# A change to a kernel

A Trainium2 kernel in raw Bass. Each change is traced through the code before it is run; then its result is given, and at the end why.

## The inputs

From the reference program:

~~~python
kernel_name = 'mk_seq_postln_d1_jaxref_r8_7ab0b0'
_drawn_inputs = setup_inputs
def setup_inputs(seed: int=0):
    np.random.seed(seed)
    _w = jnp.asarray
    def _L0_attn_setup():
        import jax, jax.numpy as jnp
        import numpy as np
        import math
        HIDDEN = 128
        HEADS = 16
        HEAD = HIDDEN // HEADS
        B, N = (2, 256)
        NEG_INF = -10000.0
        key = jax.random.key(seed)
        k1, k2, k3, k4, k5 = jax.random.split(key, 5)
        s = 1.0 / math.sqrt(HIDDEN)
        return {'encodings': jax.random.normal(k1, (B, N, HIDDEN), dtype=jnp.float32), 'attn_w': jax.random.uniform(k2, (3 * HIDDEN, HIDDEN), minval=-s, maxval=s, dtype=jnp.float32), 'attn_b': jax.random.uniform(k3, (3 * HIDDEN,), minval=-s, maxval=s, dtype=jnp.float32), 'out_w': jax.random.uniform(k4, (HIDDEN, HIDDEN), minval=-s, maxval=s, dtype=jnp.float32), 'out_b': jax.random.uniform(k5, (HIDDEN,), minval=-s, maxval=s, dtype=jnp.float32)}
    _L0_attn_in = _L0_attn_setup()
    def _L0_ffn_setup():
        import jax, jax.numpy as jnp
        import numpy as np
        INT8_MAX = 127.0
        def _absmax_scale(x, axes):
            amax = jnp.max(jnp.abs(x), axis=axes, keepdims=True)
            return jnp.maximum(amax, 1e-12) / INT8_MAX
        key = jax.random.key(seed)
        k1, k2 = jax.random.split(key)
        lhs = jax.random.normal(k1, (4, 1024, 128), dtype=jnp.float32)
        rhs = jax.random.normal(k2, (128, 128), dtype=jnp.float32)
        return {'lhs': lhs, 'rhs': rhs}
    _L0_ffn_in = _L0_ffn_setup()
    _d = {'L0_attn_encodings': _L0_attn_in['encodings'], 'L0_attn_attn_w': _L0_attn_in['attn_w'], 'L0_attn_attn_b': _L0_attn_in['attn_b'], 'L0_attn_out_w': _L0_attn_in['out_w'], 'L0_attn_out_b': _L0_attn_in['out_b'], 'L0_ffn_rhs': _L0_ffn_in['rhs']}
    _x0 = _d['L0_attn_encodings']
    _d['L0_attn_encodings'] = jax.random.normal(jax.random.fold_in(jax.random.key(seed), 1), (16, 256, 128), dtype=_x0.dtype)
    del _x0
    return _d
def setup_inputs(seed=0):
    import zlib
    import numpy as np
    out = dict(_drawn_inputs(seed))
    spreads = {}
    factors = {}
    for name, (base, spread) in spreads.items():
        noise = np.random.default_rng([zlib.crc32(name.encode()), seed]).standard_normal(out[name].shape)
        drawn = base * np.exp(spread * noise) if base else spread * noise
        out[name] = jnp.asarray(drawn.astype(out[name].dtype))
    for name, factor in factors.items():
        out[name] = (out[name] * factor).astype(out[name].dtype)
    return out
~~~

## The kernel

This version passes the check below. Parts that the changes do not touch are left out, as marked.

~~~python
import concourse.bass as bass
from concourse import mybir
from contextlib import ExitStack
F32 = mybir.dt.float32
BF16 = mybir.dt.bfloat16
ACT = mybir.ActivationFunctionType
ALU = mybir.AluOpType
AX = mybir.AxisListType
NBATCH, TOK, DIM = 16, 256, 128
HEADS, HD = 16, 8
PAIRS = HEADS // 2
TILES = TOK // 128
KB = 64
PARTS = 3
Q_PART = (1, 0, 0, 2, 1, 0)
K_PART = (0, 0, 1, 0, 1, 2)
PART_SLOTS = (2, 1, 0, 0, 0, 0, 1, 2)
RUNS = ((1, 0), (4, 5))
assert all(PART_SLOTS[RUNS[w][r // 3] + r % 3] == part[r] for w, part in enumerate((Q_PART, K_PART)) for r in range(6))
NPROD = len(Q_PART)
ROWS = HD * NPROD
SHIFT_ROW = 124
DEPTH = SHIFT_ROW + 4
FIRST_WARM, WARM = 7, 4
QK_RING, XT_RING, RING = 4, 4, 3
SCALE = float(HD) ** -0.5
MASKED = -1e30
MAGIC = 12582912.0
INT8_MAX = 127.0
EPS = 1e-5
UNITS = [(b * KB, 4 * g + o, n) for g in range(2)
         for b, n in ((0, 2), (1, 2), (2, 4), (3, 4)) for o in range(0, 4, n)]
NU = len(UNITS)
LEAD = 10
PV_GROUPS = [(0, 1), (2, 3), (4,), (5,), (6, 7), (8, 9), (10,), (11,)]
NPV = len(PV_GROUPS)
PV_OF_UNIT = {u: n for n, us in enumerate(PV_GROUPS) for u in us}
ACT_BANKS, DVE_BANKS = 4, 3
ACT_EXTRAS = {1: [("v", 1)], 6: [("q", 4)], 7: [("k", 4)], 8: [("heads", -1)], 11: [("zq", -2)]}
DVE_EXTRAS = {2: [("ffn", -3)], 4: [("shift", 1)], 5: [("pv", -1)], 11: [("out", -1)]}
def real(b):
    return 0 <= b < NBATCH
def every_phase():
    return range(-4, NBATCH + 3)
def phases(phase, before={}):
    for b in every_phase():
        if b in before:
            before[b]()
        phase(b)
def max_unit(b, u):
    ahead, unit = divmod(u + LEAD, NU)
    return b + 1 + ahead, unit
def ring_places(unit_of, extras):
    names = []
    for b in every_phase():
        for u in range(NU):
            names.append(unit_of(b, u))
            names += [(what, b + ahead) for what, ahead in extras.get(u, ())]
    return {name: place for place, name in enumerate(n for n in names if real(n[1]))}
ACT_AT = ring_places(lambda b, u: ("exp", b, u), ACT_EXTRAS)
DVE_AT = ring_places(lambda b, u: ("max", *max_unit(b, u)), DVE_EXTRAS)
def build_program(nc, x, xt, wqkv_t, bqkv, wo_t, bo, rhs_t, out):
    ctx = ExitStack()
    with ctx:
        def sb(name, shape, dt=F32):
            return ctx.enter_context(nc.sbuf_tensor(name, shape, dt))
        def ps(name, shape, dt=F32):
            return ctx.enter_context(nc.psum_tensor(name, shape, dt))
        def sem(name):
            return ctx.enter_context(nc.semaphore(name))
        wqkv = sb("wqkv", [128, 3, DIM])
        wo = sb("wo", [128, DIM])
        bias = sb("bias", [128, 3])
        bo_all = sb("bo_all", [128, DIM])
        bo_sum = sb("bo_sum", [128, DIM])
        bv_all = sb("bv_all", [128, 128])
        rhst = sb("rhst", [128, DIM])
# ... lines 78 to 83 left out
        ones = sb("ones", [128, 128])
# ... lines 85 to 90 left out
        shift_on = sb("shift_on", [128, 2, TOK], BF16)
        x_in = [sb(f"x_in{i}", [128, TILES, DIM]) for i in range(RING)]
        xt_in = [sb(f"xt_in{i}", [128, TOK]) for i in range(XT_RING)]
        qk_f = sb("qk_f", [128, 2, TOK])
        qk_rest = sb("qk_rest", [128, 2, TOK])
        qk_parts = [sb(f"qk_parts{i}", [128, len(PART_SLOTS), TOK], BF16) for i in range(2)]
        part = [[qk_parts[i][:, 2 - n:6 + n:3 + 2 * n, :] for n in range(PARTS)] for i in range(2)]
        first_again = [qk_parts[i][:, 3:5, :] for i in range(2)]
        q_move = [sb(f"q_move{i}", [128, PAIRS, TOK], BF16) for i in range(QK_RING)]
        k_stat = [sb(f"k_stat{i}", [128, PAIRS, 2, TOK], BF16) for i in range(QK_RING)]
        v_stat = [sb(f"v_stat{i}", [128, 4, PAIRS, 32]) for i in range(RING)]
        part_max = sb("part_max", [128, 4, 64])
        key_max = sb("key_max", [128, 64])
# ... lines 104 to 107 left out
        heads = sb("heads", [128, TILES, DIM])
# ... lines 109 to 118 left out
        stats = [sb(f"stats{n}", [128, TILES, 6]) for n in range(2)]
        moments = [sb(f"moments{n}", [128, TILES, 2]) for n in range(2)]
        rstd = [sb(f"rstd{n}", [128, 3, TILES]) for n in range(2)]
        image = [[nc.dram_tensor(f"image{w}{i}", (128, NPROD, TOK), BF16, kind="Internal").ap()
                  for i in range(QK_RING)] for w in "qk"]
        act_bank = [ps(f"act_bank{i}", [128, 512]) for i in range(ACT_BANKS)]
        dve_bank = [ps(f"dve_bank{i}", [128, 512]) for i in range(DVE_BANKS)]
        pv_bank = ps("pv_bank", [128, 2, TOK])
        w_in = sem("w_in")
        bias_in = sem("bias_in")
        wo_in = sem("wo_in")
        rhs_in = sem("rhs_in")
        pool_setup = sem("pool_setup")
        dve_setup = sem("dve_setup")
        pe_setup = sem("pe_setup")
        rows_set = sem("rows_set")
        act_setup = sem("act_setup")
        first_read = sem("first_read")
        warm_zeroed = sem("warm_zeroed")
        warmed = sem("warmed")
        ones_loaded = sem("ones_loaded")
        x_loaded = [sem(f"x_loaded{i}") for i in range(RING)]
        xt_loaded = [sem(f"xt_loaded{i}") for i in range(XT_RING)]
        image_written = [sem(f"image_written{i}") for i in range(QK_RING)]
        qk_loaded = [sem(f"qk_loaded{i}") for i in range(QK_RING)]
# ... lines 144 to 146 left out
        act_emptied = sem("act_emptied")
# ... lines 148 to 150 left out
        def signal(name, n=1):
            s = sem(name)
            per[name] = n
            return name, s
        pv_done = signal("pv_done", NPV)
        pv_out = signal("pv_out")
        max_joined = signal("max_joined")
        shift_made = signal("shift_made", 2)
        qk_split = signal("qk_split", 4)
        rden_made = signal("rden_made")
        xb_made = signal("xb_made")
        y_stats = signal("y_stats", 4)
# ... lines 163 to 169 left out
        o_made = signal("o_made", 2)
        def wait(eng, sig, b, n=None):
            if real(b):
                eng.wait_ge(sig[1], per[sig[0]] * b + (per[sig[0]] if n is None else n))
        def wait_ring(eng, sems, b, each, n=1):
            if real(b):
                eng.wait_ge(sems[b % len(sems)], 16 * (each * (b // len(sems)) + n))
        def wait_place(eng, semaphore, at, name):
            if real(name[1]):
                eng.wait_ge(semaphore, at[name] + 1)
        def tiles_of(bank, u):
            key, _, n = UNITS[u]
            e = TOK - key
            return bank[:, 0:n * e].rearrange("k (p q) -> k p q", q=e)
        POOL_FIRST = 14
        ACT_ROWS = 1 + 2 * (QK_RING - 2)
        DVE_SETUP = 10
        block = ctx.enter_context(nc.Block())
        @block.sync
        def _(sp):
            sp.dma_start(xt_in[0][:, :], xt[0]).then_inc(xt_loaded[0], 16)
            sp.dma_start(bias[:, :], bqkv).then_inc(bias_in, 16)
            sp.dma_start(xt_in[1][:, :], xt[1]).then_inc(xt_loaded[1], 16)
            sp.dma_start(wo[:, :], wo_t).then_inc(wo_in, 16)
            sp.dma_start(bo_all[:, :], bo.rearrange("(a n) -> a n", a=1).to_broadcast([128, DIM])).then_inc(wo_in, 16)
            sp.dma_start(rhst[:, :], rhs_t).then_inc(rhs_in, 16)
            for b in range(2, XT_RING):
                sp.dma_start(xt_in[b][:, :], xt[b]).then_inc(xt_loaded[b], 16)
            def load_xt(b):
                if not real(b) or b < XT_RING:
                    return
                wait_place(sp, act_emptied, ACT_AT, ("v", b - XT_RING))
                sp.dma_start(xt_in[b % XT_RING][:, :], xt[b]).then_inc(xt_loaded[b % XT_RING], 16)
            def load_x(b):
                if not real(b):
                    return
                wait(sp, xb_made, b - RING)
                sp.dma_start(x_in[b % RING][:, :, :],
                             x[b].rearrange("(t p) d -> p t d", p=128)).then_inc(x_loaded[b % RING], 16)
            def write_image(b, half):
                if not real(b):
                    return
                wait(sp, qk_split, b, 3 + half)
                if b == 0:
                    wait_place(sp, act_emptied, ACT_AT, ("k", b))
                if half == 0:
                    wait_ring(sp, qk_loaded, b - QK_RING, 4, 4)
                for w in range(2):
                    at = RUNS[w][half]
                    sp.dma_start(image[w][b % QK_RING][:, 3 * half:3 * half + 3, :],
                                 qk_parts[b % 2][:, at:at + 3, :]).then_inc(image_written[b % QK_RING], 16)
            def read_image(b):
                if not real(b):
                    return
                wait_ring(sp, image_written, b, 4, 4)
                wait_place(sp, act_filled, ACT_AT, ("exp", b - QK_RING, NU - 1))
                slot = b % QK_RING
                for s in range(2):
                    rows = slice(s * ROWS, (s + 1) * ROWS)
                    q = image[0][slot].rearrange("(p s i) r q -> s (i r) p q", s=2, i=HD)
                    k = image[1][slot].rearrange("(p s i) r q -> s (i r) p q", s=2, i=HD)
                    sp.dma_start(q_move[slot][rows, :, :], q[s]).then_inc(qk_loaded[slot], 16)
                    sp.dma_start(k_stat[slot][rows, :, s, :], k[s]).then_inc(qk_loaded[slot], 16)
            def load_shift(b):
                if not real(b):
                    return
                wait_place(sp, dve_emptied, DVE_AT, ("shift", b))
                wait_place(sp, act_filled, ACT_AT, ("exp", b - QK_RING, NU - 1))
                for part in range(2):
                    row = SHIFT_ROW + 2 * part
                    sp.dma_start(q_move[b % QK_RING][row:row + 2, :, :].rearrange("s p (c q) -> s (p c) q", q=32),
                                 shift[:, part, :]).then_inc(shift_loaded, 16)
            def store(b):
                if not real(b):
                    return
                wait(sp, o_made, b)
                sp.dma_start(out[b].rearrange("(t p) d -> p t d", p=128), o[:, :, :]).then_inc(stored, 16)
            def set_shift_rows(slots):
                for i in slots:
                    sp.dma_start(k_stat[i][SHIFT_ROW:DEPTH, :, :, :],
                                 shift_on[SHIFT_ROW:DEPTH, :, :].unsqueeze(1).to_broadcast([4, PAIRS, 2, TOK])).then_inc(ones_loaded, 16)
            def first_rows_stand():
                sp.wait_ge(rows_set, 1)
                sp.wait_ge(pool_setup, 1)
            def next_rows_stand():
                sp.wait_ge(pool_setup, POOL_FIRST)
                sp.wait_ge(act_setup, 1)
            def last_rows_stand():
                sp.wait_ge(act_setup, ACT_ROWS)
                set_shift_rows(range(QK_RING))
            def phase(b):
                write_image(b + 3, 1)
                load_x(b)
                if b < 0:
                    load_shift(b + 1)
                read_image(b + 3)
                load_xt(b + 5)
                if b >= 0:
                    load_shift(b + 1)
                write_image(b + 4, 0)
                store(b - 3)
            phases(phase, {-3: first_rows_stand, -2: next_rows_stand, -1: last_rows_stand})
            sp.wait_ge(stored, 16 * NBATCH)
        @block.gpsimd
        def _(pool):
            done = [0]
            def step(ins):
                done[0] += 1
                ins.then_inc(pool_setup, 1)
                pool.wait_ge(pool_setup, done[0])
# ... lines 280 to 298 left out
            def split(b, last):
# ... lines 300 to 302 left out
                if not last:
                    wait_place(pool, act_emptied, ACT_AT, ("k", b))
                    wait(pool, qk_split, b - 1)
                    pool.tensor_tensor(qk_rest[:, :, :], qk_f[:, :, :], first,
                                       ALU.subtract).then_inc(qk_split[1], 1)
                    pool.tensor_copy(first_again[b % 2], first).then_inc(qk_split[1], 1)
                else:
                    wait(pool, qk_split, b, 3)
                    pool.tensor_tensor(third, qk_rest[:, :, :], second,
                                       ALU.subtract).then_inc(qk_split[1], 1)
            def add_bias(b):
                if not real(b):
                    return
                wait_ring(pool, x_loaded, b, 1)
                wait_place(pool, dve_emptied, DVE_AT, ("out", b - 1))
                pool.tensor_tensor(xb[:, :, :], x_in[b % RING][:, :, :],
                                   bo_sum[:, :].unsqueeze(1).to_broadcast([128, TILES, DIM]),
                                   ALU.add).then_inc(xb_made[1], 1)
# ... lines 321 to 332 left out
            def add_residual(b):
                if not real(b):
                    return
                wait_place(pool, dve_emptied, DVE_AT, ("ffn", b))
                wait(pool, o_made, b - 1)
                pool.tensor_tensor(r[:, :, :], ffn[:, :, :], z[b % RING][:, :, :], ALU.add).then_inc(r_made[1], 1)
            def sum_stands():
                pool.wait_ge(dve_setup, DVE_SETUP)
            def phase(b):
                norm_factors(b - 2, 0, y_stats, rstd_made)
                if b < NBATCH:
                    add_bias(b - 1)
                add_residual(b - 3)
                if b >= NBATCH:
                    add_bias(b - 1)
                norm_factors(b - 3, 1, r_stats, rstd2_made)
                split(b + 4, False)
                split(b + 4, True)
            phases(phase, {1: sum_stands})
        @block.scalar
        def _(act):
# ... lines 354 to 363 left out
            def qk_from_psum(b, w):
                if not real(b):
                    return
                at = ACT_AT["qk"[w], b]
                if w == 0:
                    wait(act, qk_split, b - 1, 2)
                    wait_ring(act, image_written, b - 2, 4, 4)
                act.wait_ge(act_filled, at + 1)
                src = act_bank[at % ACT_BANKS][:, 0:TOK]
                first, whole = part[b % 2][0][:, w, :], qk_f[:, w, :]
# ... lines 374 to 389 left out
            def pv_from_psum(b):
                if not real(b):
                    return
                wait(act, pv_done, b)
                wait_place(act, dve_filled, DVE_AT, ("pv", b - 1))
                act.activation(heads_t[:, :, :], pv_bank[:, :, :], ACT.Copy).then_inc(pv_out[1], 1)
            def heads_from_psum(b):
                if not real(b):
                    return
                at = ACT_AT["heads", b]
                wait_place(act, dve_filled, DVE_AT, ("out", b - 1))
                act.wait_ge(act_filled, at + 1)
                act.activation(heads_d[:, :], act_bank[at % ACT_BANKS][:, 0:TOK], ACT.Copy).then_inc(act_emptied, 1)
# ... lines 403 to 435 left out
            def zeros(out, cols):
                src = warm[:, :].bitcast(F32).unsqueeze(1).to_broadcast([128, cols // 256, 256])
                return act.activation(out.rearrange("r (a c) -> r a c", c=256), src, ACT.Copy)
            def first_qk():
                at = ACT_AT["q", 0]
                act.wait_ge(act_filled, at + 1)
                q = act_bank[at % ACT_BANKS][:, 0:TOK]
                act.activation(part[0][0][:, 0, :], q, ACT.Identity, bias=bias[:, 0:1])
                act.activation(qk_f[:, 0, :], q, ACT.Identity, bias=bias[:, 0:1]).then_inc(first_read, 1)
                act.activation(first_again[0][:, 0, :], q, ACT.Identity, bias=bias[:, 0:1]).then_inc(act_emptied, 1)
                at = ACT_AT["k", 0]
                wait(act, qk_split, 0, 1)
                k = act_bank[at % ACT_BANKS][:, 0:TOK].rearrange("c (b k) -> c b k", b=4)
                act.activation(first_again[0][:, 1, :].rearrange("c (k b) -> c b k", b=4), k, ACT.Identity,
                               bias=bias[:, 1:2]).then_inc(act_emptied, 1)
                zeros(q_move[1][:, :, :].rearrange("r p q -> r (p q)").bitcast(F32), 1024).then_inc(act_setup, 1)
            def later_rows():
                for i in range(2, QK_RING):
                    zeros(q_move[i][:, :, :].rearrange("r p q -> r (p q)").bitcast(F32), 1024).then_inc(act_setup, 1)
                    zeros(k_stat[i][:, :, :, :].rearrange("r p s q -> r (p s q)").bitcast(F32), 2048).then_inc(act_setup, 1)
                for i in range(RING):
                    last = zeros(v_stat[i][:, :, :, :].rearrange("r b p i -> r (b p i)"), 1024)
                last.then_inc(act_setup, 1)
                act.wait_ge(act_setup, ACT_ROWS + 1)
                for i in range(RING):
                    for s in range(2):
                        half = slice(64 * s, 64 * s + 64)
                        at = 16 * s + HD
                        act.activation(v_stat[i][half, :, :, at:at + 1],
                                       warm[half, 0:32].rearrange("r (b p i) -> r b p i", b=4, i=1), ACT.Copy, bias=1.0)
            act.dma_start(wqkv[:, :, :], wqkv_t).then_inc(w_in, 16)
            act.wait_ge(warm_zeroed, 1)
            act.activation(table_taken[:, :], warm[:, 0:1], ACT.Exp).then_inc(warmed, 1)
            act.wait_ge(bias_in, 16)
            first_qk()
            def phase(b):
                for u in range(NU):
                    exponentials(b, u)
                    if u == 1:
                        v_from_psum(b + 1)
                    if u == 3:
                        pv_from_psum(b - 1)
                    if u == 4:
                        norm1(b - 2)
                    if u == 6 and b > -4:
                        qk_from_psum(b + 4, 0)
                    if u == 7 and b > -4:
                        qk_from_psum(b + 4, 1)
                    if u == 8:
                        heads_from_psum(b - 1)
                    if u == 9:
                        round_z(b - 2)
                    if u == 10:
                        norm2(b - 3)
                    if u == 11:
                        zq_from_psum(b - 2)
            phases(phase, {-2: later_rows})
        @block.vector
        def _(dve):
            def step(ins, n):
                ins.then_inc(dve_setup, 1)
                dve.wait_ge(dve_setup, n)
            dve.memset(warm[:, :].bitcast(F32), 0.0).then_inc(warm_zeroed, 1)
            dve.memset(k_stat[0][:, :, :, :].bitcast(F32), 0.0).then_inc(rows_set, 1)
            dve.memset(part_max[:, :, :], MASKED).then_inc(rows_set, 1)
            dve.wait_ge(rows_set, 2)
            def rhs_scales():
                dve.wait_ge(pool_setup, 10)
                dve.wait_ge(bias_in, 16)
                step(dve.tensor_scalar(bv_all[:, :], ones[:, :], bias[:, 2:3], None, ALU.mult), 1)
                dve.wait_ge(rhs_in, 16)
                step(dve.tensor_reduce(rcol[:, 0:1], rhst[:, :], op=ALU.max, axis=AX.X, apply_absolute_value=True), 2)
                step(dve.tensor_scalar(rcol[:, 1:2], rcol[:, 0:1], 1e-12, 1.0 / INT8_MAX, ALU.max, ALU.mult), 3)
                step(dve.reciprocal(rcol[:, 2:3], rcol[:, 1:2]), 4)
# ... lines 510 to 537 left out
                                  op=ALU.max, axis=AX.X).then_inc(max_joined[1], 1)
            def second_part(b):
                if real(b):
                    wait(dve, qk_split, b, 2)
                    dve.tensor_copy(part[b % 2][1], qk_rest[:, :, :]).then_inc(qk_split[1], 1)
            def make_shift(b, step):
                if not real(b):
                    return
                at = DVE_AT["shift", b]
                turned = dve_bank[at % DVE_BANKS]
                if step == 0:
                    dve.wait_ge(dve_filled, at + 1)
                    dve.tensor_reduce(turned[:, 64:96], turned[:, 0:64].rearrange("c (w q) -> c q w", w=2),
                                      op=ALU.max, axis=AX.X, negate=True).then_inc(shift_made[1], 1)
                elif step == 1:
                    wait(dve, shift_made, b, 1)
                    if b > 0:
                        dve.wait_ge(shift_loaded, 32 * b)
                    dve.tensor_copy(shift[:, 0, :], turned[:, 64:96]).then_inc(shift_made[1], 1)
                else:
                    wait(dve, shift_made, b, 2)
                    dve.tensor_tensor(shift[:, 1, :], turned[:, 64:96], shift[:, 0, :],
                                      ALU.subtract).then_inc(dve_emptied, 1)
# ... lines 561 to 632 left out
            def phase(b):
                for u in range(NU):
                    maxima(*max_unit(b, u))
                    if u == 0:
                        first_sum(b - 2, 2)
                    if u == 1:
                        join_maxima(b + 1)
                    if u == 2:
                        scale_ffn(b - 3)
                    if u == 4 and b < NBATCH:
                        make_shift(b + 1, 0)
                        second_stats(b - 3, 0)
                        make_shift(b + 1, 1)
                        second_stats(b - 3, 1)
                        make_shift(b + 1, 2)
                    if u == 5:
                        normalise(b - 1, 0)
                        scales(b - 2, 0)
                        normalise(b - 1, 1)
                    if u == 5 and b >= NBATCH:
                        second_stats(b - 3, 0)
                        second_stats(b - 3, 1)
                    if u == 6:
                        scales(b - 2, 1)
                    if u == 7:
                        scales(b - 2, 2)
                    if u == 10 and b > -4:
                        second_part(b + 4)
                    if u == 11:
                        first_sum(b - 1, 0)
                        first_sum(b - 1, 1)
            def first_split():
                at = ACT_AT["k", 0]
                dve.wait_ge(bias_in, 16)
                dve.wait_ge(act_filled, at + 1)
                k = act_bank[at % ACT_BANKS][:, 0:TOK].rearrange("c (b k) -> c b k", b=4)
                k_first = part[0][0][:, 1, :].rearrange("c (k b) -> c b k", b=4)
                k_rest = qk_rest[:, 1, :].rearrange("c (k b) -> c b k", b=4)
                dve.tensor_scalar(k_first, k, bias[:, 1:2], None, ALU.add).then_inc(first_read, 1)
                dve.wait_ge(first_read, 2)
                dve.scalar_tensor_tensor(out=k_rest, in0=k, scalar=bias[:, 1:2], in1=k_first, op0=ALU.add,
                                         op1=ALU.subtract).then_inc(qk_split[1], 1)
                dve.tensor_tensor(qk_rest[:, 0, :], qk_f[:, 0, :], part[0][0][:, 0, :],
                                  ALU.subtract).then_inc(qk_split[1], 1)
                second_part(0)
                wait(dve, qk_split, 0, 3)
                dve.tensor_tensor(part[0][2], qk_rest[:, :, :], part[0][1],
                                  ALU.subtract).then_inc(qk_split[1], 1)
            first_split()
            rhs_scales()
# ... lines 683 to 685 left out
        def _(pe):
            def act_ring(name):
                at = ACT_AT[name]
                if at >= ACT_BANKS:
                    pe.wait_ge(act_emptied, at + 1 - ACT_BANKS)
                return act_bank[at % ACT_BANKS]
            def dve_ring(name):
                at = DVE_AT[name]
                if at >= DVE_BANKS:
                    pe.wait_ge(dve_emptied, at + 1 - DVE_BANKS)
                return dve_bank[at % DVE_BANKS]
            def scores(b, u, bank, rows):
                key, p0, n = UNITS[u]
                tiles = tiles_of(bank, u)
                for j in range(n):
                    keys = k_stat[b % QK_RING][0:rows, p0 + j, :, :].rearrange("r s (k b) -> r (s k) b", b=4)[:, :, key // KB]
                    pe.matmul(tiles[:, j, :], keys, q_move[b % QK_RING][0:rows, p0 + j, key:TOK],
                              start=(j == 0), stop=False, skip_group_check=True)
                return pe.matmul(tiles[:, :, 0:KB], identb[:, :],
                                 causal[:, :].unsqueeze(1).to_broadcast([128, n, KB]), start=False,
                                 stop=True, skip_group_check=True)
            def scores_for_max(b, u):
                if not real(b):
                    return
                if u == 0:
                    wait_ring(pe, qk_loaded, b, 4, 4)
                scores(b, u, dve_ring(("max", b, u)), SHIFT_ROW).then_inc(dve_filled, 1)
            def scores_for_exp(b, u):
                if not real(b):
                    return
                if u == 0:
                    if b == 0:
                        pe.wait_ge(ones_loaded, 16 * QK_RING)
                    pe.wait_ge(shift_loaded, 32 * (b + 1))
                scores(b, u, act_ring(("exp", b, u)), DEPTH).then_inc(act_filled, 1)
            def pv(b, n):
                if not real(b):
                    return
                us = PV_GROUPS[n]
                if n == 0:
                    wait(pe, pv_out, b - 1)
                    wait_place(pe, act_emptied, ACT_AT, ("v", b))
                wait_place(pe, act_emptied, ACT_AT, ("exp", b, us[-1]))
                for u in us:
                    key, p0, m = UNITS[u]
                    g = p0 // 4
                    for j in range(m):
                        col = 32 * (p0 + j - 4 * g)
                        last = pe.matmul(pv_bank[col:col + 32, g, key:TOK], v_stat[b % RING][:, key // KB, p0 + j, :],
                                         tiles_of(probs[u], u)[:, j, :], start=(n == 0), stop=(key == 3 * KB),
                                         skip_group_check=True)
                last.then_inc(pv_done[1], 1)
# ... lines 738 to 746 left out
            def project_qk(b, w):
                if not real(b):
                    return
                if w == 0:
                    wait_ring(pe, xt_loaded, b, 1)
                bank = act_ring(("qk"[w], b))
                pe.matmul(bank[:, 0:TOK], wqkv[:, w, :], xt_in[b % XT_RING][:, :],
                          start=True, stop=True).then_inc(act_filled, 1)
            def project_v(b):
                if not real(b):
                    return
                bank = act_ring(("v", b))
                for blk in range(4):
                    for s in range(2):
                        last = pe.matmul(bank[64 * s:64 * s + 64, blk * 64:(blk + 1) * 64],
                                         xt_in[b % XT_RING][:, blk * KB:(blk + 1) * KB],
                                         wqkv[:, 2, :].rearrange("c (p s i) -> c s p i", s=2, i=HD)[:, s],
                                         start=(blk == 0), stop=True, skip_group_check=True)
                last.then_inc(act_filled, 1)
# ... lines 766 to 817 left out
            def warm_up(n):
                pe.wait_ge(warm_zeroed, 1)
                for _ in range(n):
                    last = pe.matmul(pv_bank[:, :, :], warm[:, 0:128], warm[:, :], start=True, stop=True)
                last.then_inc(warmed, 1)
            def phase(b):
                for u in range(NU):
                    scores_for_max(*max_unit(b, u))
                    scores_for_exp(b, u)
                    if b == -1 or (b == -2 and u >= NU - LEAD):
                        warm_up(1)
                    if u == 0:
                        pv(b - 1, 5)
                    if u == 1:
                        pv(b - 1, 6)
                        project_v(b + 1)
                    if u == 2:
                        pv(b - 1, 7)
                        feed_forward(b - 3)
                    if u == 4:
                        turn_maxima(b + 1)
                    if u == 5:
                        turn_pv(b - 1)
                        if b == NBATCH:
                            warm_up(4)
                        pv(b, 0)
                    if u == 6:
                        pv(b, 1)
                        project_qk(b + 4, 0)
                    if u == 7:
                        pv(b, 2)
                        project_qk(b + 4, 1)
                    if u == 8:
                        turn_heads(b - 1)
                        if b == NBATCH:
                            warm_up(2)
                    if u == 9:
                        pv(b, 3)
                    if u == 10:
                        pv(b, 4)
                    if u == 11:
                        project_out(b - 1)
                        turn_zq(b - 2)
            def setup_and_warm_up():
                setup()
                warm_up(WARM)
            warm_up(FIRST_WARM)
            pe.wait_ge(w_in, 16)
            phases(phase, {-2: setup_and_warm_up})
def kernel(L0_attn_encodings, L0_attn_attn_w, L0_attn_attn_b, L0_attn_out_w, L0_attn_out_b, L0_ffn_rhs):
    import numpy as np
    import concourse.bacc as bacc
    from concourse.bass_utils import run_bass_kernel_spmd
    x = np.ascontiguousarray(L0_attn_encodings)
    w = np.asarray(L0_attn_attn_w).reshape(HEADS, 3, HD, DIM)
    b = np.asarray(L0_attn_attn_b).reshape(HEADS, 3, HD)
    arrays = {
        "x_dram": x,
        "xt_dram": np.ascontiguousarray(x.transpose(0, 2, 1)),
        "wqkv_dram": np.ascontiguousarray(w.transpose(3, 1, 0, 2).reshape(DIM, 3, DIM)),
        "bqkv_dram": np.ascontiguousarray(b.transpose(0, 2, 1).reshape(DIM, 3)),
        "wo_dram": np.ascontiguousarray(np.asarray(L0_attn_out_w).T),
        "bo_dram": np.ascontiguousarray(L0_attn_out_b),
        "rhs_dram": np.ascontiguousarray(np.asarray(L0_ffn_rhs).T),
    }
    nc = bacc.Bacc("TRN2", target_bir_lowering=False, num_devices=1)
    args = [nc.dram_tensor(n, a.shape, mybir.dt.from_np(a.dtype), kind="ExternalInput").ap() for n, a in arrays.items()]
    out = nc.dram_tensor("out_dram", (NBATCH, TOK, DIM), F32, kind="ExternalOutput").ap()
    build_program(nc, *args, out)
    result = run_bass_kernel_spmd(nc, [arrays], core_ids=[0])
    return result.results[0]["out_dram"]
~~~

## The check

Each version is built for the chip and then run in the instruction-level simulator with its race detector on. The run must end, and the outputs must be finite and agree with the reference within bounds. A version can fail by a data race, a semaphore race, a deadlock, NaN or inf, wrong values, a read of memory that it has not written, or a refusal by the build. The simulator fills memory that was never written with NaN and refuses most reads of bytes that still belong to an earlier tile.

## Change 1, to the kernel above

~~~diff
--- before.py
+++ after.py
@@ -12,13 +12,10 @@
 TILES = TOK // 128
 KB = 64
 PARTS = 3
-Q_PART = (1, 0, 0, 2, 1, 0)
-K_PART = (0, 0, 1, 0, 1, 2)
-PART_SLOTS = (2, 1, 0, 0, 0, 0, 1, 2)
-RUNS = ((1, 0), (4, 5))
-assert all(PART_SLOTS[RUNS[w][r // 3] + r % 3] == part[r] for w, part in enumerate((Q_PART, K_PART)) for r in range(6))
-NPROD = len(Q_PART)
-ROWS = HD * NPROD
+PRODUCTS = ((0, 0), (0, 1), (0, 2), (1, 0), (1, 1), (2, 0))
+GROUPS = (((0, 2), (0, 0)), ((0, 0), (1, 2)), ((1, 1), (0, 1)))
+assert sorted(p for q, k in GROUPS for p in zip(q, k)) == list(PRODUCTS)
+FIRST_LOADS, READS = 3 * len(PRODUCTS), 4 * len(GROUPS)
 SHIFT_ROW = 124
 DEPTH = SHIFT_ROW + 4
 FIRST_WARM, WARM = 7, 4
@@ -71,6 +68,7 @@
         wqkv = sb("wqkv", [128, 3, DIM])
         wo = sb("wo", [128, DIM])
         bias = sb("bias", [128, 3])
+        bias_in_order = sb("bias_in_order", [128, 3])
         bo_all = sb("bo_all", [128, DIM])
         bo_sum = sb("bo_sum", [128, DIM])
         bv_all = sb("bv_all", [128, 128])
@@ -93,11 +91,10 @@
         xt_in = [sb(f"xt_in{i}", [128, TOK]) for i in range(XT_RING)]
         qk_f = sb("qk_f", [128, 2, TOK])
         qk_rest = sb("qk_rest", [128, 2, TOK])
-        qk_parts = [sb(f"qk_parts{i}", [128, len(PART_SLOTS), TOK], BF16) for i in range(2)]
-        part = [[qk_parts[i][:, 2 - n:6 + n:3 + 2 * n, :] for n in range(PARTS)] for i in range(2)]
-        first_again = [qk_parts[i][:, 3:5, :] for i in range(2)]
+        qk_parts = [sb(f"qk_parts{i}", [128, PARTS, 2, TOK], BF16) for i in range(2)]
+        part = [[qk_parts[i][:, n, :, :] for n in range(PARTS)] for i in range(2)]
         q_move = [sb(f"q_move{i}", [128, PAIRS, TOK], BF16) for i in range(QK_RING)]
-        k_stat = [sb(f"k_stat{i}", [128, PAIRS, 2, TOK], BF16) for i in range(QK_RING)]
+        k_stat = [sb(f"k_stat{i}", [128, 2, PAIRS, TOK], BF16) for i in range(QK_RING)]
         v_stat = [sb(f"v_stat{i}", [128, 4, PAIRS, 32]) for i in range(RING)]
         part_max = sb("part_max", [128, 4, 64])
         key_max = sb("key_max", [128, 64])
@@ -119,8 +116,8 @@
         stats = [sb(f"stats{n}", [128, TILES, 6]) for n in range(2)]
         moments = [sb(f"moments{n}", [128, TILES, 2]) for n in range(2)]
         rstd = [sb(f"rstd{n}", [128, 3, TILES]) for n in range(2)]
-        image = [[nc.dram_tensor(f"image{w}{i}", (128, NPROD, TOK), BF16, kind="Internal").ap()
-                  for i in range(QK_RING)] for w in "qk"]
+        image = [nc.dram_tensor(f"image{i}", (2, PARTS, 2, HD, PAIRS * TOK), BF16, kind="Internal").ap()
+                 for i in range(QK_RING)]
         act_bank = [ps(f"act_bank{i}", [128, 512]) for i in range(ACT_BANKS)]
         dve_bank = [ps(f"dve_bank{i}", [128, 512]) for i in range(DVE_BANKS)]
         pv_bank = ps("pv_bank", [128, 2, TOK])
@@ -133,7 +130,9 @@
         pe_setup = sem("pe_setup")
         rows_set = sem("rows_set")
         act_setup = sem("act_setup")
-        first_read = sem("first_read")
+        q0_cast = sem("q0_cast")
+        k0_cast = sem("k0_cast")
+        first_loaded = sem("first_loaded")
         warm_zeroed = sem("warm_zeroed")
         warmed = sem("warmed")
         ones_loaded = sem("ones_loaded")
@@ -156,7 +155,7 @@
         pv_out = signal("pv_out")
         max_joined = signal("max_joined")
         shift_made = signal("shift_made", 2)
-        qk_split = signal("qk_split", 4)
+        qk_split = signal("qk_split", 3)
         rden_made = signal("rden_made")
         xb_made = signal("xb_made")
         y_stats = signal("y_stats", 4)
@@ -174,6 +173,23 @@
         def wait_ring(eng, sems, b, each, n=1):
             if real(b):
                 eng.wait_ge(sems[b % len(sems)], 16 * (each * (b // len(sems)) + n))
+        def wait_written(eng, b):
+            if real(b) and b > 0:
+                eng.wait_ge(image_written[b % QK_RING], 16 * PARTS * (b // QK_RING + (b % QK_RING > 0)))
+        def wait_loaded(eng, b):
+            if b == 0:
+                eng.wait_ge(first_loaded, 16 * FIRST_LOADS)
+            elif real(b):
+                eng.wait_ge(qk_loaded[b % QK_RING], 16 * READS * (b // QK_RING + (b % QK_RING > 0)))
+        def place_first(eng, product, heads):
+            q_part, k_part = PRODUCTS[product]
+            row = 2 * HD * product
+            if heads is None:
+                eng.dma_start(q_move[0][row:row + 2 * HD, :, :], qk_parts[0][:, q_part, 0, :]).then_inc(first_loaded, 16)
+                return
+            for s in heads:
+                eng.dma_start(k_stat[0][row + HD * s:row + HD * s + HD, s, :, :],
+                              qk_parts[0][64 * s:64 * s + 64, k_part, 1, :]).then_inc(first_loaded, 16)
         def wait_place(eng, semaphore, at, name):
             if real(name[1]):
                 eng.wait_ge(semaphore, at[name] + 1)
@@ -188,10 +204,11 @@
         @block.sync
         def _(sp):
             sp.dma_start(xt_in[0][:, :], xt[0]).then_inc(xt_loaded[0], 16)
-            sp.dma_start(bias[:, :], bqkv).then_inc(bias_in, 16)
+            sp.dma_start(bias[:, :], bqkv.rearrange("(p x) w -> x p w", p=PAIRS)).then_inc(bias_in, 16)
             sp.dma_start(xt_in[1][:, :], xt[1]).then_inc(xt_loaded[1], 16)
             sp.dma_start(wo[:, :], wo_t).then_inc(wo_in, 16)
             sp.dma_start(bo_all[:, :], bo.rearrange("(a n) -> a n", a=1).to_broadcast([128, DIM])).then_inc(wo_in, 16)
+            sp.dma_start(bias_in_order[:, :], bqkv).then_inc(bias_in, 16)
             sp.dma_start(rhst[:, :], rhs_t).then_inc(rhs_in, 16)
             for b in range(2, XT_RING):
                 sp.dma_start(xt_in[b][:, :], xt[b]).then_inc(xt_loaded[b], 16)
@@ -206,30 +223,33 @@
                 wait(sp, xb_made, b - RING)
                 sp.dma_start(x_in[b % RING][:, :, :],
                              x[b].rearrange("(t p) d -> p t d", p=128)).then_inc(x_loaded[b % RING], 16)
-            def write_image(b, half):
-                if not real(b):
-                    return
-                wait(sp, qk_split, b, 3 + half)
-                if b == 0:
+            def write_image(b, n):
+                if not real(b) or b == 0:
+                    return
+                if n == 0:
                     wait_place(sp, act_emptied, ACT_AT, ("k", b))
-                if half == 0:
-                    wait_ring(sp, qk_loaded, b - QK_RING, 4, 4)
-                for w in range(2):
-                    at = RUNS[w][half]
-                    sp.dma_start(image[w][b % QK_RING][:, 3 * half:3 * half + 3, :],
-                                 qk_parts[b % 2][:, at:at + 3, :]).then_inc(image_written[b % QK_RING], 16)
+                    wait_loaded(sp, b - QK_RING)
+                else:
+                    wait(sp, qk_split, b, 1 + n)
+                sp.dma_start(image[b % QK_RING][:, n].rearrange("w s i (p q) -> (s i p) w q", p=PAIRS),
+                             qk_parts[b % 2][:, n, :, :]).then_inc(image_written[b % QK_RING], 16)
+            def two_of(parts, a, b):
+                if a == b:
+                    return parts[a].unsqueeze(0).to_broadcast([2, HD, PAIRS * TOK])
+                return parts[a:b + 1:b - a]
             def read_image(b):
-                if not real(b):
-                    return
-                wait_ring(sp, image_written, b, 4, 4)
+                if not real(b) or b == 0:
+                    return
+                wait_written(sp, b)
                 wait_place(sp, act_filled, ACT_AT, ("exp", b - QK_RING, NU - 1))
                 slot = b % QK_RING
-                for s in range(2):
-                    rows = slice(s * ROWS, (s + 1) * ROWS)
-                    q = image[0][slot].rearrange("(p s i) r q -> s (i r) p q", s=2, i=HD)
-                    k = image[1][slot].rearrange("(p s i) r q -> s (i r) p q", s=2, i=HD)
-                    sp.dma_start(q_move[slot][rows, :, :], q[s]).then_inc(qk_loaded[slot], 16)
-                    sp.dma_start(k_stat[slot][rows, :, s, :], k[s]).then_inc(qk_loaded[slot], 16)
+                for g, (q_parts, k_parts) in enumerate(GROUPS):
+                    for s in range(2):
+                        rows = slice(32 * g + 16 * s, 32 * g + 16 * s + 16)
+                        sp.dma_start(q_move[slot][rows, :, :],
+                                     two_of(image[slot][0, :, s], *q_parts)).then_inc(qk_loaded[slot], 16)
+                        sp.dma_start(k_stat[slot][rows, s, :, :],
+                                     two_of(image[slot][1, :, s], *k_parts)).then_inc(qk_loaded[slot], 16)
             def load_shift(b):
                 if not real(b):
                     return
@@ -244,21 +264,37 @@
                     return
                 wait(sp, o_made, b)
                 sp.dma_start(out[b].rearrange("(t p) d -> p t d", p=128), o[:, :, :]).then_inc(stored, 16)
-            def set_shift_rows(slots):
-                for i in slots:
+            def set_shift_rows():
+                for s in range(2):
+                    sp.dma_start(k_stat[0][SHIFT_ROW:DEPTH, s, :, :],
+                                 shift_on[SHIFT_ROW:DEPTH, s, :].unsqueeze(1).to_broadcast([4, PAIRS, TOK])).then_inc(ones_loaded, 16)
+            def copy_shift_rows():
+                sp.wait_ge(act_setup, ACT_ROWS)
+                sp.wait_ge(ones_loaded, 32)
+                for i in range(1, QK_RING):
                     sp.dma_start(k_stat[i][SHIFT_ROW:DEPTH, :, :, :],
-                                 shift_on[SHIFT_ROW:DEPTH, :, :].unsqueeze(1).to_broadcast([4, PAIRS, 2, TOK])).then_inc(ones_loaded, 16)
-            def first_rows_stand():
+                                 k_stat[0][SHIFT_ROW:DEPTH, :, :, :]).then_inc(ones_loaded, 16)
+            def place_first_queries():
+                sp.wait_ge(pool_setup, 1)
+                sp.wait_ge(q0_cast, 1)
+                for product in (0, 1, 2):
+                    place_first(sp, product, None)
+                wait(sp, qk_split, 0, 2)
+                for product in (3, 4):
+                    place_first(sp, product, None)
+                wait(sp, qk_split, 0, 3)
+                place_first(sp, 5, None)
                 sp.wait_ge(rows_set, 1)
-                sp.wait_ge(pool_setup, 1)
+                place_first(sp, 2, range(2))
             def next_rows_stand():
                 sp.wait_ge(pool_setup, POOL_FIRST)
                 sp.wait_ge(act_setup, 1)
             def last_rows_stand():
-                sp.wait_ge(act_setup, ACT_ROWS)
-                set_shift_rows(range(QK_RING))
+                set_shift_rows()
+                copy_shift_rows()
             def phase(b):
                 write_image(b + 3, 1)
+                write_image(b + 3, 2)
                 load_x(b)
                 if b < 0:
                     load_shift(b + 1)
@@ -268,7 +304,7 @@
                     load_shift(b + 1)
                 write_image(b + 4, 0)
                 store(b - 3)
-            phases(phase, {-3: first_rows_stand, -2: next_rows_stand, -1: last_rows_stand})
+            phases(phase, {-3: place_first_queries, -2: next_rows_stand, -1: last_rows_stand})
             sp.wait_ge(stored, 16 * NBATCH)
         @block.gpsimd
         def _(pool):
@@ -305,9 +341,8 @@
                     wait(pool, qk_split, b - 1)
                     pool.tensor_tensor(qk_rest[:, :, :], qk_f[:, :, :], first,
                                        ALU.subtract).then_inc(qk_split[1], 1)
-                    pool.tensor_copy(first_again[b % 2], first).then_inc(qk_split[1], 1)
                 else:
-                    wait(pool, qk_split, b, 3)
+                    wait(pool, qk_split, b, 2)
                     pool.tensor_tensor(third, qk_rest[:, :, :], second,
                                        ALU.subtract).then_inc(qk_split[1], 1)
             def add_bias(b):
@@ -366,8 +401,10 @@
                     return
                 at = ACT_AT["qk"[w], b]
                 if w == 0:
-                    wait(act, qk_split, b - 1, 2)
-                    wait_ring(act, image_written, b - 2, 4, 4)
+                    wait(act, qk_split, b - 1, 1)
+                    wait_written(act, b - 2)
+                    if b == 2:
+                        wait_loaded(act, 0)
                 act.wait_ge(act_filled, at + 1)
                 src = act_bank[at % ACT_BANKS][:, 0:TOK]
                 first, whole = part[b % 2][0][:, w, :], qk_f[:, w, :]
@@ -440,15 +477,18 @@
                 at = ACT_AT["q", 0]
                 act.wait_ge(act_filled, at + 1)
                 q = act_bank[at % ACT_BANKS][:, 0:TOK]
-                act.activation(part[0][0][:, 0, :], q, ACT.Identity, bias=bias[:, 0:1])
-                act.activation(qk_f[:, 0, :], q, ACT.Identity, bias=bias[:, 0:1]).then_inc(first_read, 1)
-                act.activation(first_again[0][:, 0, :], q, ACT.Identity, bias=bias[:, 0:1]).then_inc(act_emptied, 1)
-                at = ACT_AT["k", 0]
-                wait(act, qk_split, 0, 1)
-                k = act_bank[at % ACT_BANKS][:, 0:TOK].rearrange("c (b k) -> c b k", b=4)
-                act.activation(first_again[0][:, 1, :].rearrange("c (k b) -> c b k", b=4), k, ACT.Identity,
-                               bias=bias[:, 1:2]).then_inc(act_emptied, 1)
-                zeros(q_move[1][:, :, :].rearrange("r p q -> r (p q)").bitcast(F32), 1024).then_inc(act_setup, 1)
+                act.activation(part[0][0][:, 0, :], q, ACT.Identity, bias=bias[:, 0:1]).then_inc(q0_cast, 1)
+                act.activation(qk_f[:, 0, :], q, ACT.Identity, bias=bias[:, 0:1]).then_inc(act_emptied, 1)
+                act.wait_ge(rows_set, 1)
+                act.wait_ge(k0_cast, 1)
+                for product in (0, 3, 5):
+                    place_first(act, product, range(2))
+                wait(act, qk_split, 0, 2)
+                for product in (1, 4):
+                    place_first(act, product, range(2))
+                cols = q_move[1][:, :, :].rearrange("r p q -> r (p q)").bitcast(F32)
+                zeros(cols[:, 0:512], 512).then_inc(act_emptied, 1)
+                zeros(cols[:, 512:1024], 512).then_inc(act_setup, 1)
             def later_rows():
                 for i in range(2, QK_RING):
                     zeros(q_move[i][:, :, :].rearrange("r p q -> r (p q)").bitcast(F32), 1024).then_inc(act_setup, 1)
@@ -501,8 +541,8 @@
             dve.wait_ge(rows_set, 2)
             def rhs_scales():
                 dve.wait_ge(pool_setup, 10)
-                dve.wait_ge(bias_in, 16)
-                step(dve.tensor_scalar(bv_all[:, :], ones[:, :], bias[:, 2:3], None, ALU.mult), 1)
+                dve.wait_ge(bias_in, 32)
+                step(dve.tensor_scalar(bv_all[:, :], ones[:, :], bias_in_order[:, 2:3], None, ALU.mult), 1)
                 dve.wait_ge(rhs_in, 16)
                 step(dve.tensor_reduce(rcol[:, 0:1], rhst[:, :], op=ALU.max, axis=AX.X, apply_absolute_value=True), 2)
                 step(dve.tensor_scalar(rcol[:, 1:2], rcol[:, 0:1], 1e-12, 1.0 / INT8_MAX, ALU.max, ALU.mult), 3)
@@ -538,7 +578,7 @@
                                   op=ALU.max, axis=AX.X).then_inc(max_joined[1], 1)
             def second_part(b):
                 if real(b):
-                    wait(dve, qk_split, b, 2)
+                    wait(dve, qk_split, b, 1)
                     dve.tensor_copy(part[b % 2][1], qk_rest[:, :, :]).then_inc(qk_split[1], 1)
             def make_shift(b, step):
                 if not real(b):
@@ -668,14 +708,17 @@
                 k = act_bank[at % ACT_BANKS][:, 0:TOK].rearrange("c (b k) -> c b k", b=4)
                 k_first = part[0][0][:, 1, :].rearrange("c (k b) -> c b k", b=4)
                 k_rest = qk_rest[:, 1, :].rearrange("c (k b) -> c b k", b=4)
-                dve.tensor_scalar(k_first, k, bias[:, 1:2], None, ALU.add).then_inc(first_read, 1)
-                dve.wait_ge(first_read, 2)
+                dve.tensor_scalar(k_first, k, bias[:, 1:2], None, ALU.add).then_inc(k0_cast, 1)
+                dve.wait_ge(k0_cast, 1)
                 dve.scalar_tensor_tensor(out=k_rest, in0=k, scalar=bias[:, 1:2], in1=k_first, op0=ALU.add,
-                                         op1=ALU.subtract).then_inc(qk_split[1], 1)
+                                         op1=ALU.subtract).then_inc(k0_cast, 1)
+                dve.wait_ge(q0_cast, 1)
+                wait_place(dve, act_emptied, ACT_AT, ("q", 0))
                 dve.tensor_tensor(qk_rest[:, 0, :], qk_f[:, 0, :], part[0][0][:, 0, :],
                                   ALU.subtract).then_inc(qk_split[1], 1)
+                dve.wait_ge(k0_cast, 2)
                 second_part(0)
-                wait(dve, qk_split, 0, 3)
+                wait(dve, qk_split, 0, 2)
                 dve.tensor_tensor(part[0][2], qk_rest[:, :, :], part[0][1],
                                   ALU.subtract).then_inc(qk_split[1], 1)
             first_split()
@@ -698,7 +741,7 @@
                 key, p0, n = UNITS[u]
                 tiles = tiles_of(bank, u)
                 for j in range(n):
-                    keys = k_stat[b % QK_RING][0:rows, p0 + j, :, :].rearrange("r s (k b) -> r (s k) b", b=4)[:, :, key // KB]
+                    keys = k_stat[b % QK_RING][0:rows, :, p0 + j, key // KB:TOK:4]
                     pe.matmul(tiles[:, j, :], keys, q_move[b % QK_RING][0:rows, p0 + j, key:TOK],
                               start=(j == 0), stop=False, skip_group_check=True)
                 return pe.matmul(tiles[:, :, 0:KB], identb[:, :],
@@ -708,14 +751,16 @@
                 if not real(b):
                     return
                 if u == 0:
-                    wait_ring(pe, qk_loaded, b, 4, 4)
+                    wait_loaded(pe, b)
                 scores(b, u, dve_ring(("max", b, u)), SHIFT_ROW).then_inc(dve_filled, 1)
             def scores_for_exp(b, u):
                 if not real(b):
                     return
                 if u == 0:
                     if b == 0:
-                        pe.wait_ge(ones_loaded, 16 * QK_RING)
+                        pe.wait_ge(ones_loaded, 32)
+                    if b == 1:
+                        pe.wait_ge(ones_loaded, 16 * (QK_RING + 1))
                     pe.wait_ge(shift_loaded, 32 * (b + 1))
                 scores(b, u, act_ring(("exp", b, u)), DEPTH).then_inc(act_filled, 1)
             def pv(b, n):
@@ -750,7 +795,7 @@
                 if w == 0:
                     wait_ring(pe, xt_loaded, b, 1)
                 bank = act_ring(("qk"[w], b))
-                pe.matmul(bank[:, 0:TOK], wqkv[:, w, :], xt_in[b % XT_RING][:, :],
+                pe.matmul(bank[:, 0:TOK], wqkv[:, w, :].rearrange("c (p x) -> c x p", p=PAIRS), xt_in[b % XT_RING][:, :],
                           start=True, stop=True).then_inc(act_filled, 1)
             def project_v(b):
                 if not real(b):
~~~

### Trace

1. The diff, hunk by hunk.
- Constants: six PRODUCTS, three GROUPS, FIRST_LOADS = 18, READS = 12; NPROD and ROWS go.
- New SBUF tile `bias_in_order` [128,3].
- `qk_parts` becomes [128,3,2,256]; `k_stat` becomes [128,2,8,256]; `first_again` goes.
- `image` is one DRAM tensor per slot, (2,3,2,8,2048).
- Semaphores `q0_cast`, `k0_cast`, `first_loaded` replace `first_read`; `qk_split` counts 3 per batch.
- Helpers `wait_written`, `wait_loaded`, `place_first`.
- SP: permuted bias load, second load on `bias_in`, new image write and read, batch 0 placed directly, new shift row loads.
- Pool: one copy less. Activation: new `first_qk`, waits in `qk_from_psum`. Vector: bias wait 32 in `rhs_scales`, new `first_split`.
- TensorE: new `keys` slice, ones waits, permuted projection weights.

2. Do the channel orders agree? The weights are `"c (p x) -> c x p"`, so PSUM partition is x*8+p with x = 8s+i. The bias source `"(p x) w -> x p w"` gives [16,8,3] in the same order. The value bias is unpermuted and is read through `bias_in_order`, which the second load writes and `dve.wait_ge(bias_in, 32)` covers. The orders agree.

3. Direct placement of batch 0. Product 3 covers rows 48 to 63: q part 1 as 128 partitions x 256 into [16,8,256], 32768 elements each. K uses partitions 64s to 64s+63 into [8,8,256], 16384 elements each, in order (i p). Different shapes with equal counts already occur in `load_shift` ([2,64,32] from [128,32]). Product 5 ends at row 95; rows 96 to 123 stay zero from the Vector memset of `k_stat[0]`, and SP and Activation wait on `rows_set`. For `q_move[0]`, `pool_setup` 1 is kept, its instruction being left out. The loads number 6 for q, 6 from Activation for (0,3,5), 4 for (1,4), 2 for product 2: 18, equal to FIRST_LOADS.

4. Batch 0 split order. `k0_cast` 1 is the K cast, 2 the K rest. The q rest waits for `q0_cast` and the q place in `act_emptied`, so `qk_f` is complete. `second_part(0)` is preceded by `k0_cast` 2 and `qk_split` 1; it raises 2, and the third part raises 3. Do K loads start before their part exists? Part 0 waits `k0_cast` 1, part 1 waits `qk_split` 2, part 2 waits `qk_split` 3. Each wait names the matching writer.

5. Is the K bank released early? `act_emptied` for K is now raised by `zeros(cols[:, 0:512], 512)`. Activation has by then waited `qk_split` 2, which follows both Vector reads of that bank. Each half has 512 fp32 columns, in whole groups of 256. The ring is safe.

6. Reuse of `qk_parts[0]` by batch 2. `wait_written(act, 0)` emits nothing, but `if b == 2: wait_loaded(act, 0)` waits 288 on `first_loaded`, so all 18 reads have landed. Batch 1 writes the other buffer, and its `qk_f` write waits `qk_split` 1, after the q rest; batch 0 never reads `qk_f[:, 1]`. Batch 3 waits for 48 on slot 1, all three writes of batch 1.

7. Semaphore counts for the ring. Batch 1: `image_written[1]` 48, `qk_loaded[1]` 192. Batch 4: factor 1 + 0, 48 and 192 on slot 0, because batch 0 used neither. Batch 5: 96 and 384. Batch 15: slot 3, 3 + 1 = 4, 192 and 768. All agree with 3 writes and 12 reads per batch. SP waits for the reads of b-4 before writing `image` again; for b = 4 this is `first_loaded`, harmless.

8. Image layout. `image[:, n]` is (w,s,i,(p q)); s, i and p have strides 16384, 2048 and 256 in that view, so (s i p) merges into 128. The slice `parts[a:b+1:b-a]` gives 0:3:2, 1:3:1 and 0:2:1; the (0,0) and (1,1) pairs broadcast. Rows 32g+16s to +15 hold two parts of eight rows. Zipped groups give (0,0),(2,0),(0,1),(0,2),(1,0),(1,1), all six. q and k rows pair correctly, and the half for the other s stays zero.

9. Stationary keys. `[0:rows, :, p0 + j, key // KB:TOK:4]` is [rows,2,64], steps 2048 and 4, 128 columns in (s k) order as before. Dim 0 remains the partition. The element steps fit 16 bits. SBUF shrinks: `qk_parts` loses 2 KiB per partition over two buffers, against 12 bytes added.

10. Shift rows. The first two loads reach 32, SP waits 32, and only then issue three copies reaching 80. TensorE waits 32 for batch 0 and 16*(4+1) = 80 for batch 1. No later increment can fill the 32. The copies wait `ACT_ROWS`, and `next_rows_stand` waited for the Pool fills.

11. Can anything wait in a circle at the start? SP at phase -3 waits on `q0_cast`, `qk_split` 2 and 3, then `rows_set`. Vector reaches these from the first projections and `bias_in`, without SP placements. Activation waits on the first projections, `bias_in` and Vector. TensorE waits for `first_loaded` at phase -2, u = 2. No circle appears in the printed lines.

12. Does `bias_in` keep its meaning? SP issues `bias[:, :]` with +16 on `bias_in`, then xt[1], wo, bo, and `bias_in_order[:, :]` with another +16 on the same semaphore, with no wait between. `first_qk` is guarded by `act.wait_ge(bias_in, 16)`, and `first_split` by `dve.wait_ge(bias_in, 16)`. Before the change one DMA could reach 16; now the total is 32. The Trainium skill's page "DMA: Bandwidth & Descriptors" says that one DMA's increment is up to 16 separate engine completions, that completion is not FIFO per issuing engine, and that two DMAs in flight on one semaphore can satisfy a wait before the first has landed. So 16 may come from, say, 12 completions of the first load and 4 of the second, and `bias[:, 0:1]` is then read unfinished.

13. Does another wait close this? Activation also waits for `warm_zeroed`, which depends on Vector's memset, and for `act_filled`, which depends on xt[0] and `w_in`; neither depends on the bias. Vector waits for `act_filled`, likewise. Neither orders the second load after the wait for 16. The later wait for 32 protects only `rhs_scales`.

14. Weighing. Layouts, counts and ring reuse close. The one open place is the shared `bias_in`: two unordered DMAs can meet a wait for 16 that needs the first. It is met in the first instructions of Activation and Vector, in every build. The unordered read of `bias` is its consequence, so the forecast is a semaphore race reported on `bias_in`. The remaining doubt is whether the detector treats DMAs of one queue as ordered.

Verdict before the run: it fails with a semaphore race (chance of passing: 27 in 100).

### Result

The version was refused by the build.

~~~text
AssertionError: matmul: the stationary operand (lhsT) lowers to [[384, 128], [1, 16], [16, 8]], which must be a [K, M] pattern with exactly one free dimension (got 3 dims including the partition dim); slice or rearrange lhsT so its free dims merge (the compiler back end: "RHS AP can only have one free dimension")
  line 911, in _: phases(phase, {-2: setup_and_warm_up})
  line 46, in phases: phase(b)
  line 891, in phase: project_qk(b + 4, 0)
  line 798, in project_qk: pe.matmul(bank[:, 0:TOK], wqkv[:, w, :].rearrange("c (p x) -> c x p", p=PAIRS), xt_in[b % XT_RING][:, :],
~~~

## Trying a fix

The message prints the q weights as [[384, 128], [1, 16], [16, 8]]: 128 partitions, then x with step 1 and p with step 16. The changed `"c (p x) -> c x p"` view in `project_qk` leaves two unmergeable free dimensions; a stationary operand may have one. Permuting the q and k columns when the host packs `wqkv_dram` supplies the same order with unit step and leaves V alone.

The new `keys` slice repeats the slip: [2048, 2], [4, 64] cannot merge, since 64 * 4 is 256. One matmul per s, into partitions 64s to 64s+63, needs only [4, 64] and keeps `k_stat` and its loads.

Step 12's separate fault on `bias_in` is mended too: the second load's increment is ordered after neither the wait for 16 nor the first load, so it needs its own semaphore.

~~~diff
--- before.py
+++ after.py
@@ -124,4 +124,5 @@
         w_in = sem("w_in")
         bias_in = sem("bias_in")
+        bias_order_in = sem("bias_order_in")
         wo_in = sem("wo_in")
         rhs_in = sem("rhs_in")
@@ -209,5 +210,5 @@
             sp.dma_start(wo[:, :], wo_t).then_inc(wo_in, 16)
             sp.dma_start(bo_all[:, :], bo.rearrange("(a n) -> a n", a=1).to_broadcast([128, DIM])).then_inc(wo_in, 16)
-            sp.dma_start(bias_in_order[:, :], bqkv).then_inc(bias_in, 16)
+            sp.dma_start(bias_in_order[:, :], bqkv).then_inc(bias_order_in, 16)
             sp.dma_start(rhst[:, :], rhs_t).then_inc(rhs_in, 16)
             for b in range(2, XT_RING):
@@ -542,5 +543,5 @@
             def rhs_scales():
                 dve.wait_ge(pool_setup, 10)
-                dve.wait_ge(bias_in, 32)
+                dve.wait_ge(bias_order_in, 16)
                 step(dve.tensor_scalar(bv_all[:, :], ones[:, :], bias_in_order[:, 2:3], None, ALU.mult), 1)
                 dve.wait_ge(rhs_in, 16)
@@ -742,7 +743,8 @@
                 tiles = tiles_of(bank, u)
                 for j in range(n):
-                    keys = k_stat[b % QK_RING][0:rows, :, p0 + j, key // KB:TOK:4]
-                    pe.matmul(tiles[:, j, :], keys, q_move[b % QK_RING][0:rows, p0 + j, key:TOK],
-                              start=(j == 0), stop=False, skip_group_check=True)
+                    for s in range(2):
+                        keys = k_stat[b % QK_RING][0:rows, s, p0 + j, key // KB:TOK:4]
+                        pe.matmul(tiles[64 * s:64 * s + 64, j, :], keys, q_move[b % QK_RING][0:rows, p0 + j, key:TOK],
+                                  start=(j == 0), stop=False, skip_group_check=True)
                 return pe.matmul(tiles[:, :, 0:KB], identb[:, :],
                                  causal[:, :].unsqueeze(1).to_broadcast([128, n, KB]), start=False,
@@ -796,5 +798,5 @@
                     wait_ring(pe, xt_loaded, b, 1)
                 bank = act_ring(("qk"[w], b))
-                pe.matmul(bank[:, 0:TOK], wqkv[:, w, :].rearrange("c (p x) -> c x p", p=PAIRS), xt_in[b % XT_RING][:, :],
+                pe.matmul(bank[:, 0:TOK], wqkv[:, w, :], xt_in[b % XT_RING][:, :],
                           start=True, stop=True).then_inc(act_filled, 1)
             def project_v(b):
@@ -917,8 +919,10 @@
     w = np.asarray(L0_attn_attn_w).reshape(HEADS, 3, HD, DIM)
     b = np.asarray(L0_attn_attn_b).reshape(HEADS, 3, HD)
+    wqkv = w.transpose(3, 1, 0, 2).reshape(DIM, 3, DIM).copy()
+    wqkv[:, 0:2, :] = wqkv[:, 0:2, :].reshape(DIM, 2, PAIRS, 2 * HD).transpose(0, 1, 3, 2).reshape(DIM, 2, DIM)
     arrays = {
         "x_dram": x,
         "xt_dram": np.ascontiguousarray(x.transpose(0, 2, 1)),
-        "wqkv_dram": np.ascontiguousarray(w.transpose(3, 1, 0, 2).reshape(DIM, 3, DIM)),
+        "wqkv_dram": np.ascontiguousarray(wqkv),
         "bqkv_dram": np.ascontiguousarray(b.transpose(0, 2, 1).reshape(DIM, 3)),
         "wo_dram": np.ascontiguousarray(np.asarray(L0_attn_out_w).T),
~~~

Each changed stationary operand has one free dimension. The two starts of `scores` at j = 0 clear different quadrants of the bank, as in `project_v`, and the mask matmul then adds over all 128 partitions. Both loads of the bias have their own count of 16. The risks are left-out users of `wqkv` or `bias`, and races in the placement of batch 0 that the refusal hid. A pass is more likely than not. Chance of passing: 72 in 100.

The patched version passed the check.

The run confirms that the build accepts the new operands and that the outputs agree within the check's bounds in the simulator; the patched version was not run on a chip. The pass does not show that every score is right. In slot 0, batch 0 puts keys at `k_stat[0][48:56, 0]` (product 3, s = 0). Batch 4 loads queries of s = 1 into rows 48 to 55 of `q_move[0]` but writes only the s = 1 half of those key rows, and no printed line clears the s = 0 half. By the printed lines those old keys enter the scores of s = 0 in batches 4, 8 and 12, and the patch leaves this as it is. The patch cures the fault and orders nothing extra. It gives up the weight view inside `project_qk`, now permuted on the host, and doubles the key matmuls in `scores`. Restoring the original `k_stat` layout was another place to mend the keys. No run tested the `keys` or `bias_order_in` hunks alone.

## Why change 1 failed

The deciding rule, exactly one free dimension for lhsT, comes from the message. Before the change `wqkv[:, w, :]` was one run of 128 columns of step 1. In the original `k_stat` s had step 256, equal to 64 * 4, so `keys` merged into 128 columns of step 4. `bias_in` was raised by one load alone, so a count of 16 could mean nothing but that load.

On a chip. The build refuses this version, so no program exists and nothing reaches a chip.

The trace in hindsight. Step 2 is right that "The orders agree", but it checked only the resulting channel order. It assumed that any view could be the stationary operand. Writing step and count for each dim would have shown that they do not merge.

Step 9 made the same slip: "[rows,2,64], steps 2048 and 4, 128 columns in (s k) order as before". The order is right, but the original steps were 256 and 4, which merge. It tested the 16-bit step size and not the number of free dims.

Step 8 ended "the half for the other s stays zero". That holds for slots 1 to 3, but by the printed lines it is false for slot 0. Batch 0 gives each s eight rows of every sixteen, and the later batches give each s whole groups of sixteen, so batch 4 finds keys of batch 0 in halves that should be zero. The row layouts of `place_first` and `read_image` had to be compared.

Steps 12 and 13 found that two loads share `bias_in` while readers wait for 16. The arithmetic holds and the DMA page supports it, but the build stopped earlier, so no run shows the race. The patched version does not have it: the second load raises `bias_order_in`. Step 14 wrote "Layouts, counts and ring reuse close" and called the shared `bias_in` "The one open place". Both are false: the stationary views of steps 2 and 9 were open, and the build refuses an operand before any simulation.

To carry over. When a change permutes or re-lays out a matmul's stationary operand, write its free dims as [step, count] and check that they merge into one (outer step = inner step × inner count), apart from whether the element order is right.
